# Reordered start and end of the sixteen-block pipeline: block 1's attention brought ahead of block 0's feed-forward, the first transpose moved to other PSUM banks, the last-but-one output store moved later

A Trainium2 kernel in raw Bass, reviewed for correctness before it was run.

## The reference

~~~python
import numpy as np
import jax
import jax.numpy as jnp
def _softmax(x, axis=-1):
    return jax.nn.softmax(x, axis=axis)
def _gelu(x):
    return jax.nn.gelu(x, approximate=True)
def _silu(x):
    return jax.nn.silu(x)
def _sigmoid(x):
    return jax.nn.sigmoid(x)
def _layernorm(x, axis=-1, eps=1e-05):
    m = jnp.mean(x, axis=axis, keepdims=True)
    v = jnp.var(x, axis=axis, keepdims=True)
    return (x - m) / jnp.sqrt(v + eps)
def _scatter_add(tgt, idx, src, axis=0):
    return tgt.at[idx].add(src)
def _segment_sum(src, seg, n):
    return jax.ops.segment_sum(src, seg, n)
kernel_name = 'mk_seq_postln_d1_jaxref_r4_d13f98'
def setup_inputs(seed: int=0):
    np.random.seed(seed)
    _w = jnp.asarray
    def _L0_attn_setup():
        import jax, jax.numpy as jnp
        import numpy as np
        NUM_HEADS = 32
        EPS = 1e-15
        key = jax.random.key(seed)
        k1, k2, k3, k4 = jax.random.split(key, 4)
        B, N, C = (8, 1024, 256)
        x = jax.random.normal(k1, (B, N, C), dtype=jnp.float32)
        qkv_weight = jax.random.normal(k2, (3 * C, C), dtype=jnp.float32) * C ** (-0.5)
        proj_weight = jax.random.normal(k3, (C, C), dtype=jnp.float32) * C ** (-0.5)
        proj_bias = jax.random.normal(k4, (C,), dtype=jnp.float32) * 0.01
        return {'x': x, 'qkv_weight': qkv_weight, 'proj_weight': proj_weight, 'proj_bias': proj_bias}
    _L0_attn_in = _L0_attn_setup()
    def _L0_ffn_setup():
        import jax, jax.numpy as jnp
        import numpy as np
        DIM = 256
        HIDDEN = 768
        SCALE = 1.0 / 127.0
        def _dequant(w_int, dtype):
            return w_int.astype(dtype) * jnp.asarray(SCALE, dtype)
        key = jax.random.key(seed)
        k_x, k_g, k_u, k_d = jax.random.split(key, 4)
        x = jax.random.normal(k_x, (4, 512, DIM), dtype=jnp.float32)
        w_gate = jax.random.randint(k_g, (HIDDEN, DIM), -127, 128, dtype=jnp.int32)
        w_up = jax.random.randint(k_u, (HIDDEN, DIM), -127, 128, dtype=jnp.int32)
        w_down = jax.random.randint(k_d, (DIM, HIDDEN), -127, 128, dtype=jnp.int32)
        return {'x': x, 'w_gate': w_gate, 'w_up': w_up, 'w_down': w_down}
    _L0_ffn_in = _L0_ffn_setup()
    _d = {'L0_attn_x': _L0_attn_in['x'], 'L0_attn_qkv_weight': _L0_attn_in['qkv_weight'], 'L0_attn_proj_weight': _L0_attn_in['proj_weight'], 'L0_attn_proj_bias': _L0_attn_in['proj_bias'], 'L0_ffn_w_gate': _L0_ffn_in['w_gate'], 'L0_ffn_w_up': _L0_ffn_in['w_up'], 'L0_ffn_w_down': _L0_ffn_in['w_down']}
    _x0 = _d['L0_attn_x']
    _d['L0_attn_x'] = jax.random.normal(jax.random.fold_in(jax.random.key(seed), 1), (16, 512, 256), dtype=_x0.dtype)
    del _x0
    return _d
def reference(L0_attn_x, L0_attn_qkv_weight, L0_attn_proj_weight, L0_attn_proj_bias, L0_ffn_w_gate, L0_ffn_w_up, L0_ffn_w_down):
    def _L0_attn_ref(x, qkv_weight, proj_weight, proj_bias):
        import jax, jax.numpy as jnp
        import numpy as np
        NUM_HEADS = 32
        EPS = 1e-15
        B, N, C = x.shape
        H = NUM_HEADS
        D = C // H
        qkv = jax.nn.relu(jnp.einsum('bnc,oc->bno', x, qkv_weight))
        qkv = qkv.reshape(B, N, 3, H, D)
        q, k, v = (qkv[:, :, 0], qkv[:, :, 1], qkv[:, :, 2])
        v_pad = jnp.concatenate([v, jnp.ones((B, N, H, 1), dtype=v.dtype)], axis=-1)
        vk = jnp.einsum('bnhe,bnhd->bhed', v_pad.astype(jnp.float32), k.astype(jnp.float32))
        vk_q = jnp.einsum('bhed,bnhd->bnhe', vk, q.astype(jnp.float32))
        proj_input = (vk_q[..., :D] / (vk_q[..., D:] + EPS)).astype(qkv.dtype)
        proj_input = proj_input.reshape(B, N, C)
        y = jnp.einsum('bnc,oc->bno', proj_input, proj_weight) + proj_bias
        return y
    def _L0_ffn_ref(x, w_gate, w_up, w_down):
        import jax, jax.numpy as jnp
        import numpy as np
        DIM = 256
        HIDDEN = 768
        SCALE = 1.0 / 127.0
        def _dequant(w_int, dtype):
            return w_int.astype(dtype) * jnp.asarray(SCALE, dtype)
        wg = _dequant(w_gate, x.dtype)
        wu = _dequant(w_up, x.dtype)
        wd = _dequant(w_down, x.dtype)
        gate = jnp.einsum('bsd,hd->bsh', x, wg)
        up = jnp.einsum('bsd,hd->bsh', x, wu)
        h = jax.nn.silu(gate) * up
        return jnp.einsum('bsh,dh->bsd', h, wd)
    x = L0_attn_x
    x = _layernorm(x + _L0_attn_ref(x, L0_attn_qkv_weight, L0_attn_proj_weight, L0_attn_proj_bias), axis=-1)
    x = _layernorm(x + _L0_ffn_ref(x, L0_ffn_w_gate, L0_ffn_w_up, L0_ffn_w_down), axis=-1)
    return x
_drawn_inputs = setup_inputs
def setup_inputs(seed=0):
    import zlib
    import numpy as np
    out = dict(_drawn_inputs(seed))
    spreads = {}
    factors = {'L0_attn_proj_bias': 4.639}
    for name, (base, spread) in spreads.items():
        noise = np.random.default_rng([zlib.crc32(name.encode()), seed]).standard_normal(out[name].shape)
        drawn = base * np.exp(spread * noise) if base else spread * noise
        out[name] = jnp.asarray(drawn.astype(out[name].dtype))
    for name, factor in factors.items():
        out[name] = (out[name] * factor).astype(out[name].dtype)
    return out
~~~

## The kernel before

This version passed the check below.

~~~python
from contextlib import ExitStack
import numpy as np
import concourse.bass as bass
from concourse import mybir
FP32 = mybir.dt.float32
FP32R = mybir.dt.float32r
INT32 = mybir.dt.int32
ALU = mybir.AluOpType
ACT = mybir.ActivationFunctionType
AX = mybir.AxisListType
P = 128
NB, TB = 16, 512
C = 256
HEADS, HD = 32, 8
HID = 768
KC = C // P
HH = HEADS // KC
NT = TB // P
NH = HID // P
BANK = 512
VW = P + 2
NW = P + HH
DEN_EPS = 1e-15
LN_EPS = 1e-5
WSCALE = float(np.float32(1.0 / 127.0))
class Stage:
    def __init__(self, sem, step=1):
        self.sem, self.step = sem, step
    def done(self, instruction):
        return instruction.then_inc(self.sem, self.step)
    def wait(self, engine, b):
        if not isinstance(b, int) or b >= 0:
            engine.wait_ge(self.sem, (b + 1) * self.step)
def build(nc, x, xT, q_w, kv_w, proj_w, bias, gate_w, up_w, down_w, shape_consts, out):
    ctx = ExitStack()
    with ctx:
        def sb(name, shape, dt=FP32):
            return ctx.enter_context(nc.sbuf_tensor(name, shape, dt))
        def stage(name, step=1):
            return Stage(ctx.enter_context(nc.semaphore(name)), step)
        def stages(name, n):
            return [stage(f"{name}{k}") for k in range(n)]
        consts = sb("consts", [P, 2 * P + HH])
        ident = consts[:, 0:P]
        hblock = consts[:, P:2 * P]
        hcol = consts[:, 2 * P:]
        bias_sb = sb("bias_sb", [P, C])
        ones_col = sb("ones_col", [P, 1])
        wq_raw, wkv_raw = sb("wq_raw", [P, KC, C]), sb("wkv_raw", [P, KC, 2 * C])
        wp_raw = sb("wp_raw", [P, KC, C])
        wg_raw = sb("wg_raw", [P, KC, HID], INT32)
        wu_raw = sb("wu_raw", [P, KC, HID], INT32)
        wd_raw = sb("wd_raw", [P, NH, C], INT32)
        wq_hi, wq_lo = sb("wq_hi", [P, KC, C], FP32R), sb("wq_lo", [P, KC, C], FP32R)
        wkv_hi, wkv_lo = sb("wkv_hi", [P, KC, 2 * C], FP32R), sb("wkv_lo", [P, KC, 2 * C], FP32R)
        wp_hi, wp_lo = sb("wp_hi", [P, KC, C], FP32R), sb("wp_lo", [P, KC, C], FP32R)
        wg_hi, wg_lo = sb("wg_hi", [P, KC, HID], FP32R), sb("wg_lo", [P, KC, HID], FP32R)
        wu_hi, wu_lo = sb("wu_hi", [P, KC, HID], FP32R), sb("wu_lo", [P, KC, HID], FP32R)
        wd_hi, wd_lo = sb("wd_hi", [P, NH, C], FP32R), sb("wd_lo", [P, NH, C], FP32R)
        lo_squares = sb("lo_squares", [P, 3])
        lo_flag = sb("lo_flag", [1, 1])
        xT_raw = sb("xT_raw", [P, KC, TB])
        xT_hi, xT_lo = sb("xT_hi", [P, KC, TB], FP32R), sb("xT_lo", [P, KC, TB], FP32R)
        x_raw = sb("x_raw", [P, NT * C])
        xb = sb("xb", [P, NT * C])
        qT, qT_first = sb("qT", [P, KC, TB]), sb("qT_first", [P, KC, TB])
        kv = sb("kv", [P, NT, 2 * KC, VW])
        vk = sb("vk", [P, KC, NW])
        den = sb("den", [P, NT, HEADS])
        rden = sb("rden", [P, NT, HEADS])
        att = sb("att", [P, NT, C])
        attT_hi, attT_lo = sb("attT_hi", [P, KC, TB], FP32R), sb("attT_lo", [P, KC, TB], FP32R)
        r1 = sb("r1", [P, NT, C])
        st1, mv1 = sb("st1", [P, NT, 6]), sb("mv1", [P, NT, 2])
        ve1, rstd1 = sb("ve1", [P, NT]), sb("rstd1", [P, NT])
        x1, x1_last = sb("x1", [P, NT, C]), sb("x1_last", [P, NT, C])
        x1T_hi, x1T_lo = sb("x1T_hi", [P, KC, TB], FP32R), sb("x1T_lo", [P, KC, TB], FP32R)
        silu = sb("silu", [P, 2, TB])
        h = sb("h", [P, NH, TB])
        lo_junk = h[:].rearrange("p j t -> p (j t)")[:, 0:KC * HID]
        h_hi, h_lo = sb("h_hi", [P, NH, TB], FP32R), sb("h_lo", [P, NH, TB], FP32R)
        r2 = sb("r2", [P, NT, C])
        st2, mv2 = sb("st2", [P, NT, 6]), sb("mv2", [P, NT, 2])
        ve2, rstd2 = sb("ve2", [P, NT]), sb("rstd2", [P, NT])
        out_sb, out_last = sb("out_sb", [P, NT, C]), sb("out_last", [P, NT, C])
        minus_half, ln_eps = sb("minus_half", [P, NT]), sb("ln_eps", [P, NT])
        gate_ps = [ctx.enter_context(nc.psum_tensor(f"gate_ps{n}", [P, BANK], FP32)) for n in range(2)]
        up_ps = [ctx.enter_context(nc.psum_tensor(f"up_ps{n}", [P, BANK], FP32)) for n in range(2)]
        abcd = ctx.enter_context(nc.psum_tensor("abcd_ps", [P, 4, BANK], FP32))
        A, B, CC, D = (abcd[:, n, :] for n in range(4))
        num_ps = abcd[:, :, 0:KC * NW].rearrange("p t (k n) -> p t k n", k=KC)
        wq_in, wkv_in, wp_in, wg_in, wu_in, wd_in = (stage(f"{n}_in", 16) for n in ("wq", "wkv", "wp", "wg", "wu", "wd"))
        consts_in, bias_in = stage("consts_in", 16), stage("bias_in", 16)
        wq_hi_ok, wq_lo_ok, wkv_hi_ok, wkv_lo_ok = (stage(f"{n}_ok") for n in ("wq_hi", "wq_lo", "wkv_hi", "wkv_lo"))
        w_hi_ok, wp_lo_ok, ffn_lo_ok = stage("w_hi_ok"), stage("wp_lo_ok"), stages("ffn_lo_ok", 3)
        squares_ok, flag_mm, flag_ok = stages("squares_ok", 3), stage("flag_mm"), stage("flag_ok")
        ones_ok, pool_consts_ok = stage("ones_ok"), stage("pool_consts_ok")
        xT_in, x_in, stored = stage("xT_in", 16), stage("x_in", 16), stage("stored", 16)
        xT_hi_ok, xT_lo_ok, xb_ok = stage("xT_hi_ok"), stage("xT_lo_ok"), stage("xb_ok")
        q_mm, q_ok = stages("q_mm", KC), stages("q_ok", KC)
        kv_mm, kv_ok = stages("kv_mm", NT), stages("kv_ok", NT)
        vk_mm, ksum_ok, vk_ok = stage("vk_mm"), stage("ksum_ok"), stage("vk_ok")
        num_mm, den_ok, rden_ok, att_ok = stage("num_mm"), stage("den_ok"), stage("rden_ok"), stage("att_ok")
        attT_mm, attT_hi_ok, attT_lo_ok = stages("attT_mm", KC), stages("attT_hi_ok", KC), stages("attT_lo_ok", KC)
        proj_mm, r1_ok = stages("proj_mm", 2), stages("r1_ok", 2)
        st1_ok, mv1_ok, ve1_ok, rstd1_ok, x1_ok = (stage(f"{n}_ok") for n in ("st1", "mv1", "ve1", "rstd1", "x1"))
        x1T_mm, x1T_hi_ok, x1T_lo_ok = stages("x1T_mm", KC), stages("x1T_hi_ok", KC), stages("x1T_lo_ok", KC)
        gate_mm, up_mm = stages("gate_mm", NH), stages("up_mm", NH)
        silu_ok, h_ok = stages("silu_ok", NH), stages("h_ok", NH)
        h_hi_ok, h_lo_ok = stages("h_hi_ok", NH), stages("h_lo_ok", NH)
        down_mm, r2_ok = stages("down_mm", 2), stages("r2_ok", 2)
        st2_ok, mv2_ok, ve2_ok, rstd2_ok, out_ok = (stage(f"{n}_ok") for n in ("st2", "mv2", "ve2", "rstd2", "out"))
        st2_pair, mv2_pair, ve2_pair = stages("st2_pair", 2), stages("mv2_pair", 2), stages("ve2_pair", 2)
        rstd2_pair, out_pair = stages("rstd2_pair", 2), stages("out_pair", 2)
        def f32(tile):
            return tile.bitcast(FP32)
        block = ctx.enter_context(nc.Block())
        @block.sync
        def _(sp):
            def load_xT(b):
                xT_lo_ok.wait(sp, b - 1)
                xT_in.done(sp.dma_start(xT_raw[:], xT[b]))
            def step(n):
                any_n = not isinstance(n, int)
                if any_n or n + 1 < NB:
                    load_xT(n + 1)
                if any_n or n >= 2:
                    out_ok.wait(sp, n - 2)
                    stored.done(sp.dma_start(out[n - 2], out_sb[:].rearrange("p t c -> p (t c)")))
                    stored.wait(sp, n - 2)
                if any_n or n < NB:
                    xb_ok.wait(sp, n - 1)
                    x_in.done(sp.dma_start(x_raw[:], x[n]))
            load_xT(0)
            wq_in.done(sp.dma_start(wq_raw[:], q_w))
            wkv_in.done(sp.dma_start(wkv_raw[:], kv_w))
            consts_in.done(sp.dma_start(consts[:], shape_consts))
            x_in.done(sp.dma_start(x_raw[:], x[0]))
            bias_in.done(sp.dma_start(bias_sb[:], bias.partition_broadcast(P)))
            wp_in.done(sp.dma_start(wp_raw[:], proj_w))
            load_xT(1)
            wg_in.done(sp.dma_start(wg_raw[:], gate_w))
            wu_in.done(sp.dma_start(wu_raw[:], up_w))
            wd_in.done(sp.dma_start(wd_raw[:], down_w))
            step(1)
            with sp.Fori(2, NB - 1) as n:
                step(n)
            step(NB - 1)
            step(NB)
            for n in range(2):
                out_pair[n].wait(sp, 0)
                halves = slice(n * 2 * C, (n + 1) * 2 * C)
                stored.done(sp.dma_start(out[NB - 1][:, halves],
                                         out_last[:, 2 * n:2 * n + 2, :].rearrange("p t c -> p (t c)")))
            sp.wait_ge(stored.sem, 16 * (NB + 1))
        @block.gpsimd
        def _(pool):
            nc.gpsimd.memset(ln_eps[:], LN_EPS)
            pool_consts_ok.done(nc.gpsimd.memset(minus_half[:], -0.5))
            def rstd(b, mv, mv_ok, ve, ve_ok, rs, rs_ok, tiles=slice(0, NT)):
                mv_ok.wait(pool, b)
                ve_ok.done(nc.gpsimd.tensor_tensor(ve[:, tiles], mv[:, tiles, 1], ln_eps[:, tiles], ALU.add))
                ve_ok.wait(pool, b)
                rs_ok.done(nc.gpsimd.tensor_tensor(rs[:, tiles], ve[:, tiles], minus_half[:, tiles], ALU.pow))
            def rstd_1(b):
                rstd(b, mv1, mv1_ok, ve1, ve1_ok, rstd1, rstd1_ok)
            def rstd_2(b):
                rstd(b, mv2, mv2_ok, ve2, ve2_ok, rstd2, rstd2_ok)
            def xT_lo_of(b):
                xT_hi_ok.wait(pool, b)
                xT_lo_ok.done(nc.gpsimd.tensor_tensor(xT_lo[:], xT_raw[:], f32(xT_hi[:]), ALU.subtract))
            def xb_of(b):
                x_in.wait(pool, b)
                r1_ok[1].wait(pool, b - 1)
                xb_ok.done(nc.gpsimd.tensor_tensor(
                    xb[:].rearrange("p (t c) -> p t c", t=NT), x_raw[:].rearrange("p (t c) -> p t c", t=NT),
                    bias_sb[:].unsqueeze(1).to_broadcast([P, NT, C]), ALU.add))
            wq_hi_ok.wait(pool, 0)
            wq_lo_ok.done(nc.gpsimd.tensor_tensor(wq_lo[:], wq_raw[:], f32(wq_hi[:]), ALU.subtract))
            pool_consts_ok.wait(pool, 0)
            bias_in.wait(pool, 0)
            xb_of(0)
            rstd_1(0)
            with pool.Fori(1, NB - 1) as i:
                xT_lo_of(i + 1)
                xb_of(i)
                rstd_1(i)
                rstd_2(i - 1)
            xb_of(NB - 1)
            rstd_1(NB - 1)
            rstd_2(NB - 2)
            for n in range(2):
                rstd(0, mv2, mv2_pair[n], ve2, ve2_pair[n], rstd2, rstd2_pair[n], slice(2 * n, 2 * n + 2))
        @block.scalar
        def _(act):
            def relu(dst, src, ok):
                ok.done(nc.scalar.activation(dst, src, ACT.Relu))
            def rounded(dst, src, ok):
                ok.done(nc.scalar.activation(dst, src, ACT.Copy))
            def silu_of(b, *blocks):
                for j in blocks:
                    gate_mm[j].wait(act, b)
                    silu_ok[j].done(nc.scalar.activation(silu[:, j % 2, :], gate_ps[j % 2][:], ACT.Silu, scale=WSCALE))
            def h_hi_of(b, *blocks):
                for j in blocks:
                    h_ok[j].wait(act, b)
                    rounded(h_hi[:, j, :], h[:, j, :], h_hi_ok[j])
            def xT_hi_of(b):
                xT_in.wait(act, b)
                kv_mm[NT - 1].wait(act, b - 1)
                rounded(xT_hi[:], xT_raw[:], xT_hi_ok)
            def q_relu(b, banks=(CC, D), dst=qT):
                for k in range(KC):
                    q_mm[k].wait(act, b)
                    relu(dst[:, k, :], banks[k], q_ok[k])
            def kv_relu(t, b, bank):
                kv_mm[t].wait(act, b)
                relu(kv[:, t, :, 0:P], bank.rearrange("p (n c) -> p n c", c=P), kv_ok[t])
            def T_hi_of(b, T_mm, T_hi, T_hi_ok, banks):
                for k in range(KC):
                    T_mm[k].wait(act, b)
                    rounded(T_hi[:, k, :], banks[k], T_hi_ok[k])
            def attT_hi_of(b):
                T_hi_of(b, attT_mm, attT_hi, attT_hi_ok, (A, B))
            def x1T_hi_of(b):
                T_hi_of(b, x1T_mm, x1T_hi, x1T_hi_ok, (CC, D))
            nc.scalar.preload_act_table(ACT.Silu)
            wq_in.wait(act, 0)
            rounded(wq_hi[:], wq_raw[:], wq_hi_ok)
            wkv_in.wait(act, 0)
            rounded(wkv_hi[:], wkv_raw[:], wkv_hi_ok)
            q_relu(0, dst=qT_first)
            for t in range(NT):
                kv_relu(t, 0, (A, B)[t % 2])
            xT_hi_of(1)
            q_relu(1, (gate_ps[0][:], gate_ps[1][:]))
            kv_relu(0, 1, up_ps[0][:])
            kv_relu(1, 1, up_ps[1][:])
            attT_hi_of(0)
            kv_relu(2, 1, gate_ps[0][:])
            kv_relu(3, 1, gate_ps[1][:])
            for n, lo in enumerate((wg_lo, wu_lo, wd_lo)):
                ffn_lo_ok[n].wait(act, 0)
                if n:
                    squares_ok[n - 1].wait(act, 0)
                squares_ok[n].done(nc.scalar.activation(
                    lo_junk, f32(lo[:]).rearrange("p a b -> p (a b)"), ACT.Square, accum_out=lo_squares[:, n:n + 1]))
            x1T_hi_of(0)
            def step(i, qkv=True):
                silu_of(i - 1, 0)
                if qkv:
                    xT_hi_of(i + 1)
                h_hi_of(i - 1, 0)
                silu_of(i - 1, 1)
                h_hi_of(i - 1, 1)
                silu_of(i - 1, 2, 3)
                h_hi_of(i - 1, 2, 3)
                attT_hi_of(i)
                silu_of(i - 1, 4, 5)
                h_hi_of(i - 1, 4, 5)
                if qkv:
                    q_relu(i + 1)
                    kv_relu(0, i + 1, A)
                    kv_relu(1, i + 1, B)
                x1T_hi_of(i)
                if qkv:
                    kv_relu(2, i + 1, A)
                    kv_relu(3, i + 1, B)
            with act.Fori(1, NB - 1) as i:
                step(i)
            step(NB - 1, qkv=False)
            silu_of(NB - 1, 0)
            for j in range(NH):
                if j + 1 < NH:
                    silu_of(NB - 1, j + 1)
                h_hi_of(NB - 1, j)
        @block.vector
        def _(dve):
            def rounded(hi, raw, ok, n=0):
                ok.done(nc.vector.tensor_copy(hi, raw))
                ok.wait(dve, n)
            def minus_hi(lo, raw, hi):
                return nc.vector.tensor_tensor(lo, raw, f32(hi), ALU.subtract)
            def h_of(b, *blocks):
                for j in blocks:
                    silu_ok[j].wait(dve, b)
                    up_mm[j].wait(dve, b)
                    h_ok[j].done(nc.vector.scalar_tensor_tensor(
                        out=h[:, j, :], in0=up_ps[j % 2][:], scalar=WSCALE, in1=silu[:, j % 2, :],
                        op0=ALU.mult, op1=ALU.mult))
            def h_lo_of(b, *blocks):
                for j in blocks:
                    h_hi_ok[j].wait(dve, b)
                    h_lo_ok[j].done(minus_hi(h_lo[:, j, :], h[:, j, :], h_hi[:, j, :]))
            def xT_lo_of(b):
                xT_hi_ok.wait(dve, b)
                xT_lo_ok.done(minus_hi(xT_lo[:], xT_raw[:], xT_hi[:]))
            def vk_of(b):
                vk_mm.wait(dve, b)
                vkv = A[:, 0:KC * VW].rearrange("p (k n) -> p k n", k=KC)
                nc.vector.tensor_tensor(vk[:, :, 0:P], vkv[:, :, 0:P],
                                        hblock.unsqueeze(1).to_broadcast([P, KC, P]), ALU.mult)
                vk_ok.done(nc.vector.tensor_tensor(vk[:, :, P:NW], vkv[:, :, P:P + 1].to_broadcast([P, KC, HH]),
                                                   hcol.unsqueeze(1).to_broadcast([P, KC, HH]), ALU.mult))
            def att_of(b):
                num_mm.wait(dve, b)
                den_ok.done(nc.vector.tensor_scalar(
                    den[:].rearrange("p t (k n) -> p t k n", k=KC), num_ps[:, :, :, P:NW], DEN_EPS, None, ALU.add))
                den_ok.wait(dve, b)
                rden_ok.done(nc.vector.reciprocal(rden[:], den[:]))
                rden_ok.wait(dve, b)
                for t in range(NT):
                    last = nc.vector.tensor_tensor(
                        att[:, t, :].rearrange("p (k n e) -> p k n e", k=KC, e=HD),
                        num_ps[:, t, :, 0:P].rearrange("p k (n e) -> p k n e", e=HD),
                        rden[:, t, :].rearrange("p (k n) -> p k n", k=KC).unsqueeze(3).to_broadcast([P, KC, HH, HD]),
                        ALU.mult)
                att_ok.done(last)
            def T_lo_of(b, T_hi_ok, T_lo_ok, T_hi, T_lo, banks):
                for k in range(KC):
                    T_hi_ok[k].wait(dve, b)
                    T_lo_ok[k].done(minus_hi(T_lo[:, k, :], banks[k], T_hi[:, k, :]))
            def attT_lo_of(b):
                T_lo_of(b, attT_hi_ok, attT_lo_ok, attT_hi, attT_lo, (A, B))
            def x1T_lo_of(b):
                T_lo_of(b, x1T_hi_ok, x1T_lo_ok, x1T_hi, x1T_lo, (CC, D))
            def pair(tile, n):
                return tile[:, 2 * n:2 * n + 2, :].rearrange("p t c -> p (t c)")
            def stats(st, r, n, ok=None):
                for t in (2 * n, 2 * n + 1):
                    last = nc.vector.bn_stats(st[:, t, :], r[:, t, :])
                if ok:
                    ok.done(last)
            def aggregated(st, mv, ok, tiles=range(NT)):
                for t in tiles:
                    last = nc.vector.bn_aggr(mv[:, t, :], st[:, t, :])
                ok.done(last)
            def r1_of(b):
                xb_ok.wait(dve, b)
                for n in range(2):
                    proj_mm[n].wait(dve, b)
                    r1_ok[n].done(nc.vector.tensor_tensor(pair(r1, n), (CC, D)[n],
                                                          xb[:, n * 2 * C:(n + 1) * 2 * C], ALU.add))
                    r1_ok[n].wait(dve, b)
                    stats(st1, r1, n, st1_ok if n else None)
            def r2_add(b, n, x1_of_b):
                down_mm[n].wait(dve, b)
                r2_ok[n].done(nc.vector.scalar_tensor_tensor(
                    out=pair(r2, n), in0=(A, B)[n], scalar=WSCALE, in1=pair(x1_of_b, n), op0=ALU.mult, op1=ALU.add))
            def normed(dst, r, mv, rs, ok, tiles=range(NT)):
                for t in tiles:
                    last = nc.vector.tensor_scalar(dst[:, t, :], r[:, t, :], mv[:, t, 0:1], rs[:, t:t + 1],
                                                   ALU.subtract, ALU.mult)
                ok.done(last)
            def x1_of(b, dst):
                rstd1_ok.wait(dve, b)
                normed(dst, r1, mv1, rstd1, x1_ok)
            def out_of(b):
                rstd2_ok.wait(dve, b)
                normed(out_sb, r2, mv2, rstd2, out_ok)
            xT_in.wait(dve, 0)
            xT_hi_ok.done(nc.vector.tensor_copy(xT_hi[:], xT_raw[:]))
            xT_lo_of(0)
            wkv_hi_ok.wait(dve, 0)
            wkv_lo_ok.done(minus_hi(wkv_lo[:], wkv_raw[:], wkv_hi[:]))
            nc.vector.memset(kv[:, :, :, P:VW], 1.0)
            ones_ok.done(nc.vector.memset(ones_col[:], 1.0))
            wp_in.wait(dve, 0)
            rounded(wp_hi[:], wp_raw[:], w_hi_ok, 0)
            wp_lo_ok.done(minus_hi(wp_lo[:], wp_raw[:], wp_hi[:]))
            wg_in.wait(dve, 0)
            rounded(wg_hi[:], wg_raw[:], w_hi_ok, 1)
            ffn_lo_ok[0].done(minus_hi(wg_lo[:], wg_raw[:], wg_hi[:]))
            xT_lo_of(1)
            consts_in.wait(dve, 0)
            vk_of(0)
            wu_in.wait(dve, 0)
            rounded(wu_hi[:], wu_raw[:], w_hi_ok, 2)
            ffn_lo_ok[1].done(minus_hi(wu_lo[:], wu_raw[:], wu_hi[:]))
            att_of(0)
            attT_lo_of(0)
            wd_in.wait(dve, 0)
            rounded(wd_hi[:], wd_raw[:], w_hi_ok, 3)
            ffn_lo_ok[2].done(minus_hi(wd_lo[:], wd_raw[:], wd_hi[:]))
            r1_of(0)
            st1_ok.wait(dve, 0)
            aggregated(st1, mv1, mv1_ok)
            x1_of(0, x1)
            flag_mm.wait(dve, 0)
            flag_ok.done(nc.vector.reduce_sum(lo_flag[:], up_ps[0][0:1, 0:3], AX.X))
            x1T_lo_of(0)
            with dve.Fori(1, NB - 1) as i:
                h_of(i - 1, 0)
                h_lo_of(i - 1, 0)
                vk_of(i)
                h_of(i - 1, 1)
                h_lo_of(i - 1, 1)
                att_of(i)
                h_of(i - 1, 2, 3)
                h_lo_of(i - 1, 2, 3)
                attT_lo_of(i)
                h_of(i - 1, 4, 5)
                h_lo_of(i - 1, 4, 5)
                r1_of(i)
                st1_ok.wait(dve, i)
                r2_add(i - 1, 0, x1)
                aggregated(st1, mv1, mv1_ok)
                r2_ok[0].wait(dve, i - 1)
                stats(st2, r2, 0)
                r2_add(i - 1, 1, x1)
                r2_ok[1].wait(dve, i - 1)
                stats(st2, r2, 1, st2_ok)
                st2_ok.wait(dve, i - 1)
                x1_of(i, x1)
                aggregated(st2, mv2, mv2_ok)
                out_of(i - 1)
                x1T_lo_of(i)
            i = NB - 1
            h_of(i - 1, 0)
            h_lo_of(i - 1, 0)
            vk_of(i)
            h_of(i - 1, 1)
            h_lo_of(i - 1, 1)
            att_of(i)
            h_of(i - 1, 2, 3)
            h_lo_of(i - 1, 2, 3)
            attT_lo_of(i)
            h_of(i - 1, 4, 5)
            h_lo_of(i - 1, 4, 5)
            r1_of(i)
            st1_ok.wait(dve, i)
            aggregated(st1, mv1, mv1_ok)
            x1_of(i, x1_last)
            r2_add(i - 1, 0, x1)
            x1T_lo_of(i)
            r2_ok[0].wait(dve, i - 1)
            stats(st2, r2, 0)
            r2_add(i - 1, 1, x1)
            r2_ok[1].wait(dve, i - 1)
            stats(st2, r2, 1, st2_ok)
            st2_ok.wait(dve, i - 1)
            aggregated(st2, mv2, mv2_ok)
            stored.wait(dve, i - 2)
            out_of(i - 1)
            i = NB
            h_of(i - 1, 0)
            for j in range(NH):
                if j + 1 < NH:
                    h_of(i - 1, j + 1)
                h_lo_of(i - 1, j)
            for n in range(2):
                tiles = range(2 * n, 2 * n + 2)
                r2_add(i - 1, n, x1_last)
                r2_ok[n].wait(dve, i - 1)
                stats(st2, r2, n, st2_pair[n])
                st2_pair[n].wait(dve, 0)
                aggregated(st2, mv2, mv2_pair[n], tiles)
            for n in range(2):
                rstd2_pair[n].wait(dve, 0)
                normed(out_last, r2, mv2, rstd2, out_pair[n], range(2 * n, 2 * n + 2))
        @block.tensor
        def _(pe):
            mm = nc.tensor.matmul
            flag = pe.alloc_register("ffn_weights_need_lo")
            def add_up(dst, pairs, start=True, stop=True):
                for n, (lhsT, rhs) in enumerate(pairs):
                    last = mm(dst, lhsT, rhs, start=start and n == 0, stop=stop and n == len(pairs) - 1)
                return last
            def q_of(b, banks=(CC, D), free=None):
                for k in range(KC):
                    o = slice(k * P, (k + 1) * P)
                    if free:
                        free[k].wait(pe, b - 1)
                    add_up(banks[k], [(wq_hi[:, c, o], xt[:, c, :]) for c in range(KC) for xt in (xT_hi, xT_lo)],
                           stop=False)
                    if isinstance(b, int) and b == 0 and k == 0:
                        wq_lo_ok.wait(pe, 0)
                    q_mm[k].done(add_up(banks[k], [(wq_lo[:, c, o], xT_hi[:, c, :]) for c in range(KC)], start=False))
            def kv_of(t, b, bank):
                tok = slice(t * P, (t + 1) * P)
                kv_mm[t].done(add_up(bank, [p for c in range(KC) for p in (
                    (xT_lo[:, c, tok], wkv_hi[:, c, :]),
                    (xT_hi[:, c, tok], wkv_hi[:, c, :]),
                    (xT_hi[:, c, tok], wkv_lo[:, c, :]))]))
            def vk_of(b):
                kv_ok[NT - 1].wait(pe, b)
                for k in range(KC):
                    vk_mm_last = add_up(A[:, k * VW:(k + 1) * VW],
                                        [(kv[:, t, k, 0:P], kv[:, t, KC + k, :]) for t in range(NT)])
                vk_mm.done(vk_mm_last)
            def num_of(b, q=qT):
                vk_ok.wait(pe, b)
                q_ok[KC - 1].wait(pe, b)
                for t in range(NT):
                    for k in range(KC):
                        last = mm(abcd[:, t, k * NW:(k + 1) * NW], q[:, k, t * P:(t + 1) * P], vk[:, k, :],
                                  start=True, stop=True)
                num_mm.done(last)
            def transposed(src, banks, mms):
                for k in range(KC):
                    for t in range(NT):
                        last = nc.tensor.transpose(banks[k][:, t * P:(t + 1) * P], src[:, t, k * P:(k + 1) * P], ident)
                    mms[k].done(last)
            def attT_of(b):
                att_ok.wait(pe, b)
                transposed(att, (A, B), attT_mm)
            def x1T_of(b, src):
                x1_ok.wait(pe, b)
                transposed(src, (CC, D), x1T_mm)
            def proj_of(b):
                attT_lo_ok[KC - 1].wait(pe, b)
                for t in range(NT):
                    tok = slice(t * P, (t + 1) * P)
                    last = add_up((CC, D)[t // 2][:, (t % 2) * C:(t % 2 + 1) * C], [p for c in range(KC) for p in (
                        (attT_lo[:, c, tok], wp_hi[:, c, :]),
                        (attT_hi[:, c, tok], wp_hi[:, c, :]),
                        (attT_hi[:, c, tok], wp_lo[:, c, :]))])
                    if t % 2:
                        proj_mm[t // 2].done(last)
            def gate_up(b, *blocks):
                for j in blocks:
                    if j == 0:
                        x1T_lo_ok[KC - 1].wait(pe, b)
                    if j >= 2:
                        h_ok[j - 2].wait(pe, b)
                    o = slice(j * P, (j + 1) * P)
                    gate_hi, up_hi, gate_lo, up_lo = (
                        [(w[:, c, o], x1T[:, c, :]) for c in range(KC) for x1T in (x1T_hi, x1T_lo)]
                        for w in (wg_hi, wu_hi, wg_lo, wu_lo))
                    gate, up = gate_ps[j % 2][:], up_ps[j % 2][:]
                    add_up(gate, gate_hi[:-1], stop=False)
                    add_up(up, up_hi[:-1], stop=False)
                    with pe.If_ne(flag, 0):
                        add_up(gate, gate_lo, start=False, stop=False)
                        add_up(up, up_lo, start=False, stop=False)
                    gate_mm[j].done(add_up(gate, gate_hi[-1:], start=False))
                    up_mm[j].done(add_up(up, up_hi[-1:], start=False))
            def down_of(b, tiles=range(NT)):
                for t in tiles:
                    tok = slice(t * P, (t + 1) * P)
                    dst = (A, B)[t // 2][:, (t % 2) * C:(t % 2 + 1) * C]
                    for j in range(NH):
                        if t == 0:
                            h_lo_ok[j].wait(pe, b)
                        if j == NH - 1:
                            with pe.If_ne(flag, 0):
                                add_up(dst, [(part[:, jj, tok], wd_lo[:, jj, :]) for jj in range(NH)
                                             for part in (h_hi, h_lo)], start=False, stop=False)
                        last = add_up(dst, [(h_hi[:, j, tok], wd_hi[:, j, :]), (h_lo[:, j, tok], wd_hi[:, j, :])],
                                      start=j == 0, stop=j == NH - 1)
                    if t % 2:
                        down_mm[t // 2].done(last)
            def last_part(i):
                down_of(i - 1)
                xT_lo_ok.wait(pe, i + 1)
                q_of(i + 1, free=r1_ok)
                for t in range(2):
                    r2_ok[t].wait(pe, i - 1)
                    kv_of(t, i + 1, (A, B)[t])
                q_ok[KC - 1].wait(pe, i + 1)
                x1T_of(i, x1)
                for t in range(2, NT):
                    kv_ok[t - 2].wait(pe, i + 1)
                    kv_of(t, i + 1, (A, B)[t % 2])
            def middle_part(i):
                gate_up(i - 1, 1)
                num_of(i)
                gate_up(i - 1, 2, 3)
                attT_of(i)
                gate_up(i - 1, 4, 5)
                proj_of(i)
            wq_hi_ok.wait(pe, 0)
            xT_lo_ok.wait(pe, 0)
            q_of(0)
            wkv_lo_ok.wait(pe, 0)
            for t in range(NT):
                kv_ok[t % 2].wait(pe, 0 if t >= 2 else -1)
                kv_of(t, 0, (A, B)[t % 2])
            ones_ok.wait(pe, 0)
            vk_of(0)
            xT_lo_ok.wait(pe, 1)
            q_of(1, (gate_ps[0][:], gate_ps[1][:]))
            num_of(0, qT_first)
            kv_of(0, 1, up_ps[0][:])
            kv_of(1, 1, up_ps[1][:])
            consts_in.wait(pe, 0)
            attT_of(0)
            q_ok[0].wait(pe, 1)
            kv_of(2, 1, gate_ps[0][:])
            wp_lo_ok.wait(pe, 0)
            proj_of(0)
            q_ok[1].wait(pe, 1)
            kv_of(3, 1, gate_ps[1][:])
            vk_of(1)
            squares_ok[2].wait(pe, 0)
            flag_mm.done(mm(up_ps[0][0:1, 0:3], ones_col[:], lo_squares[:], start=True, stop=True))
            x1T_of(0, x1)
            flag_ok.wait(pe, 0)
            pe.reg_load(flag, lo_flag[:].bitcast(INT32))
            gate_up(0, 0)
            middle_part(1)
            last_part(1)
            with pe.Fori(2, NB - 1) as i:
                gate_up(i - 1, 0)
                vk_of(i)
                middle_part(i)
                last_part(i)
            i = NB - 1
            gate_up(i - 1, 0)
            vk_of(i)
            middle_part(i)
            down_of(i - 1, range(0, NT - 1))
            x1T_of(i, x1_last)
            down_of(i - 1, range(NT - 1, NT))
            gate_up(i, *range(NH))
            r2_ok[1].wait(pe, i - 1)
            down_of(i)
def kernel(L0_attn_x, L0_attn_qkv_weight, L0_attn_proj_weight, L0_attn_proj_bias,
           L0_ffn_w_gate, L0_ffn_w_up, L0_ffn_w_down):
    import concourse.bacc as bacc
    from concourse.bass_utils import run_bass_kernel_spmd
    def blocks(w):
        w = np.asarray(w)
        return np.ascontiguousarray(w.T.reshape(w.shape[1] // P, P, w.shape[0]).transpose(1, 0, 2))
    x = np.ascontiguousarray(np.asarray(L0_attn_x))
    head = np.arange(P) // HD
    arrays = {
        "x_tok": x.reshape(NB, P, NT * C),
        "x_chan": np.ascontiguousarray(x.reshape(NB, P, NT, KC, P).transpose(0, 4, 3, 2, 1)).reshape(NB, P, KC, TB),
        "w_q": blocks(np.asarray(L0_attn_qkv_weight)[:C]),
        "w_kv": blocks(np.asarray(L0_attn_qkv_weight)[C:]),
        "w_proj": blocks(L0_attn_proj_weight),
        "b_proj": np.asarray(L0_attn_proj_bias),
        "w_gate": blocks(L0_ffn_w_gate),
        "w_up": blocks(L0_ffn_w_up),
        "w_down": blocks(L0_ffn_w_down),
        "shape_consts": np.concatenate([np.eye(P), head[:, None] == head[None, :], head[:, None] == np.arange(HH)],
                                       axis=1).astype(np.float32),
    }
    nc = bacc.Bacc("TRN2", target_bir_lowering=False, num_devices=1)
    args = [nc.dram_tensor(n, a.shape, mybir.dt.from_np(a.dtype), kind="ExternalInput").ap() for n, a in arrays.items()]
    out = nc.dram_tensor("out", (NB, P, NT * C), FP32, kind="ExternalOutput").ap()
    build(nc, *args, out)
    result = run_bass_kernel_spmd(nc, [arrays], core_ids=[0])
    return result.results[0]["out"].reshape(x.shape)
~~~

## The change

The change shortens the pipeline's fill and drain. In the prologue, block 1's `vk_of` and `num_of` run before block 0's gate and up products, and its `att_of` before `h_of(0, 0)`. Block 0's `x1` transpose moves to `gate_ps[1]` and `up_ps[1]`, so that banks A to D can hold block 1's numerators. At the end, VectorE computes the first two hidden blocks of the last batch before it normalises block 14, so that TensorE is not kept waiting for `h_ok`.

~~~diff
--- before.py
+++ after.py
@@ -221,10 +221,10 @@
                     T_mm[k].wait(act, b)
                     rounded(T_hi[:, k, :], banks[k], T_hi_ok[k])
             def attT_hi_of(b):
                 T_hi_of(b, attT_mm, attT_hi, attT_hi_ok, (A, B))
-            def x1T_hi_of(b):
-                T_hi_of(b, x1T_mm, x1T_hi, x1T_hi_ok, (CC, D))
+            def x1T_hi_of(b, banks=(CC, D)):
+                T_hi_of(b, x1T_mm, x1T_hi, x1T_hi_ok, banks)
             nc.scalar.preload_act_table(ACT.Silu)
             wq_in.wait(act, 0)
             rounded(wq_hi[:], wq_raw[:], wq_hi_ok)
             wkv_in.wait(act, 0)
@@ -244,9 +244,9 @@
                 if n:
                     squares_ok[n - 1].wait(act, 0)
                 squares_ok[n].done(nc.scalar.activation(
                     lo_junk, f32(lo[:]).rearrange("p a b -> p (a b)"), ACT.Square, accum_out=lo_squares[:, n:n + 1]))
-            x1T_hi_of(0)
+            x1T_hi_of(0, (gate_ps[1][:], up_ps[1][:]))
             def step(i, qkv=True):
                 silu_of(i - 1, 0)
                 if qkv:
                     xT_hi_of(i + 1)
@@ -321,10 +321,10 @@
                     T_hi_ok[k].wait(dve, b)
                     T_lo_ok[k].done(minus_hi(T_lo[:, k, :], banks[k], T_hi[:, k, :]))
             def attT_lo_of(b):
                 T_lo_of(b, attT_hi_ok, attT_lo_ok, attT_hi, attT_lo, (A, B))
-            def x1T_lo_of(b):
-                T_lo_of(b, x1T_hi_ok, x1T_lo_ok, x1T_hi, x1T_lo, (CC, D))
+            def x1T_lo_of(b, banks=(CC, D)):
+                T_lo_of(b, x1T_hi_ok, x1T_lo_ok, x1T_hi, x1T_lo, banks)
             def pair(tile, n):
                 return tile[:, 2 * n:2 * n + 2, :].rearrange("p t c -> p (t c)")
             def stats(st, r, n, ok=None):
                 for t in (2 * n, 2 * n + 1):
@@ -384,19 +384,14 @@
             ffn_lo_ok[2].done(minus_hi(wd_lo[:], wd_raw[:], wd_hi[:]))
             r1_of(0)
             st1_ok.wait(dve, 0)
             aggregated(st1, mv1, mv1_ok)
+            vk_of(1)
             x1_of(0, x1)
             flag_mm.wait(dve, 0)
             flag_ok.done(nc.vector.reduce_sum(lo_flag[:], up_ps[0][0:1, 0:3], AX.X))
-            x1T_lo_of(0)
-            with dve.Fori(1, NB - 1) as i:
-                h_of(i - 1, 0)
-                h_lo_of(i - 1, 0)
-                vk_of(i)
-                h_of(i - 1, 1)
-                h_lo_of(i - 1, 1)
-                att_of(i)
+            x1T_lo_of(0, (gate_ps[1][:], up_ps[1][:]))
+            def second_part(i):
                 h_of(i - 1, 2, 3)
                 h_lo_of(i - 1, 2, 3)
                 attT_lo_of(i)
                 h_of(i - 1, 4, 5)
@@ -414,8 +409,21 @@
                 x1_of(i, x1)
                 aggregated(st2, mv2, mv2_ok)
                 out_of(i - 1)
                 x1T_lo_of(i)
+            att_of(1)
+            for j in range(2):
+                h_of(0, j)
+                h_lo_of(0, j)
+            second_part(1)
+            with dve.Fori(2, NB - 1) as i:
+                h_of(i - 1, 0)
+                h_lo_of(i - 1, 0)
+                vk_of(i)
+                h_of(i - 1, 1)
+                h_lo_of(i - 1, 1)
+                att_of(i)
+                second_part(i)
             i = NB - 1
             h_of(i - 1, 0)
             h_lo_of(i - 1, 0)
             vk_of(i)
@@ -439,14 +447,14 @@
             r2_ok[1].wait(dve, i - 1)
             stats(st2, r2, 1, st2_ok)
             st2_ok.wait(dve, i - 1)
             aggregated(st2, mv2, mv2_ok)
-            stored.wait(dve, i - 2)
-            out_of(i - 1)
             i = NB
-            h_of(i - 1, 0)
+            h_of(i - 1, 0, 1)
+            stored.wait(dve, i - 3)
+            out_of(i - 2)
             for j in range(NH):
-                if j + 1 < NH:
+                if j >= 1 and j + 1 < NH:
                     h_of(i - 1, j + 1)
                 h_lo_of(i - 1, j)
             for n in range(2):
                 tiles = range(2 * n, 2 * n + 2)
@@ -503,11 +511,11 @@
                     mms[k].done(last)
             def attT_of(b):
                 att_ok.wait(pe, b)
                 transposed(att, (A, B), attT_mm)
-            def x1T_of(b, src):
+            def x1T_of(b, src, banks=(CC, D)):
                 x1_ok.wait(pe, b)
-                transposed(src, (CC, D), x1T_mm)
+                transposed(src, banks, x1T_mm)
             def proj_of(b):
                 attT_lo_ok[KC - 1].wait(pe, b)
                 for t in range(NT):
                     tok = slice(t * P, (t + 1) * P)
@@ -561,11 +569,14 @@
                 x1T_of(i, x1)
                 for t in range(2, NT):
                     kv_ok[t - 2].wait(pe, i + 1)
                     kv_of(t, i + 1, (A, B)[t % 2])
-            def middle_part(i):
+            def first_part(i):
+                gate_up(i - 1, 0)
+                vk_of(i)
                 gate_up(i - 1, 1)
                 num_of(i)
+            def middle_part(i):
                 gate_up(i - 1, 2, 3)
                 attT_of(i)
                 gate_up(i - 1, 4, 5)
                 proj_of(i)
@@ -584,31 +595,30 @@
             kv_of(0, 1, up_ps[0][:])
             kv_of(1, 1, up_ps[1][:])
             consts_in.wait(pe, 0)
             attT_of(0)
-            q_ok[0].wait(pe, 1)
-            kv_of(2, 1, gate_ps[0][:])
+            for t in range(2, NT):
+                q_ok[t - 2].wait(pe, 1)
+                kv_of(t, 1, gate_ps[t - 2][:])
             wp_lo_ok.wait(pe, 0)
             proj_of(0)
-            q_ok[1].wait(pe, 1)
-            kv_of(3, 1, gate_ps[1][:])
             vk_of(1)
+            r1_ok[1].wait(pe, 0)
+            num_of(1)
             squares_ok[2].wait(pe, 0)
             flag_mm.done(mm(up_ps[0][0:1, 0:3], ones_col[:], lo_squares[:], start=True, stop=True))
-            x1T_of(0, x1)
+            x1T_of(0, x1, (gate_ps[1][:], up_ps[1][:]))
             flag_ok.wait(pe, 0)
             pe.reg_load(flag, lo_flag[:].bitcast(INT32))
-            gate_up(0, 0)
+            gate_up(0, 0, 1)
             middle_part(1)
             last_part(1)
             with pe.Fori(2, NB - 1) as i:
-                gate_up(i - 1, 0)
-                vk_of(i)
+                first_part(i)
                 middle_part(i)
                 last_part(i)
             i = NB - 1
-            gate_up(i - 1, 0)
-            vk_of(i)
+            first_part(i)
             middle_part(i)
             down_of(i - 1, range(0, NT - 1))
             x1T_of(i, x1_last)
             down_of(i - 1, range(NT - 1, NT))
~~~

## The check

The check is the build for the chip, then a run in the instruction-level simulator with its race detector on. The run must end, and the outputs must be finite and agree with the reference within bounds. The ways it can end:

A. it passes
B. a data race: two accesses to the same memory (SBUF, PSUM or DRAM) that nothing orders, a PSUM bank conflict among them
C. a semaphore race: a wait that different increments can meet, or an increment or clear that is not ordered with a wait and can change what the wait sees
D. deadlock or hang: instructions wait on each other for ever, whether the build finds the cycle, the simulator stops, or the run times out
E. NaN or inf turns up in an output or on the way
F. wrong values: finite, but they differ from the reference by more than the check allows
G. a read of memory that was never written or still holds another tile's data, or an access out of bounds
H. the build refuses the kernel: no space, an operand or instruction that the hardware rules do not allow, or a check of the builder such as low-precision accumulation
I. the chip stops the program with an error

## The review, before the run

**Borrowed banks for the first transpose (riskiest).** `x1T_of(0, x1, (gate_ps[1][:], up_ps[1][:]))` overwrites two banks last filled by `kv_of(3, 1, …)` and `kv_of(1, 1, …)`.
- Their readers are `kv_relu(3, 1)` and `kv_relu(1, 1)` on ScalarE. `vk_of(1)` has already waited `kv_ok[NT - 1]` ≥ 2, and `kv_relu(3, 1)` is the later of the two.
- ScalarE, VectorE and TensorE all pass the same bank pair.
- The next writer is `gate_up(0, 0, 1)`. Block j=1 has no wait of its own, but j=0 waits `x1T_lo_ok[KC - 1]`. That follows both VectorE subtractions, and each of those waited `x1T_hi_ok[k]` from ScalarE. Both readers are finished.
- `up_ps[0]` holds the flag sum. `flag_ok.wait(pe, 0)` precedes `gate_up`.
- `gate_ps[0]` was last read by `kv_relu(2, 1)`, also before `kv_ok[3]`.

**Early `num_of(1)` over A to D.**
- A: read by `vk_of(1)` on VectorE and covered by `vk_ok` ≥ 2.
- B: read for block 0's `attT`. `proj_of(0)` waited `attT_lo_ok[1]`.
- CC and D: read by `r1_of(0)` and covered by the new `r1_ok[1].wait(pe, 0)`. `r1_ok[0]` comes earlier in the same VectorE stream.
- Until `attT_of(1)` waits `att_ok` ≥ 2, TensorE writes only gate and up banks, so `att_of(1)` reads undisturbed numerators.
- `vk`, `qT` and `att`: for `vk` and `att`, `num_of(0)` and `attT_of(0)` precede the matmuls that release the new writers. `q_relu(2)` follows `q_mm` of block 2, issued after `num_of(1)`.

**Moved `kv_of(2, 1)` and `kv_of(3, 1)`.** Each waits `q_ok[t - 2]` ≥ 2, so the q bank it replaces has been read. The kv rows they lead to were read by `vk_of(0)`, earlier on TensorE. `xT_hi` is replaced only after `kv_mm[3]` reaches 2.

**Deadlock in the prologue.**
- TensorE: `proj_of(0)`, `vk_of(1)`, `num_of(1)`, flag, `x1T_of(0)`, `gate_up(0, 0, 1)`.
- VectorE: `r1_of(0)`, `vk_of(1)`, `x1_of(0)`, flag sum, `x1T_lo_of(0)`, `att_of(1)`, `h_of(0, 0)`.
- ScalarE: `kv_relu(3, 1)`, three squares, `x1T_hi_of(0)`, `silu_of(0, 0)`.
- Every wait points to something earlier in this combined order. `gate_up(0, 2)` needs `h_ok[0]`, which comes after `att_of(1)`, whose numerators are already issued.

**Trip counts.** VectorE runs `second_part(1)`, then 2 to 14 in the loop, then 15. TensorE runs 1 unrolled, 2 to 14, then 15. `vk_ok`, `num_mm`, `att_ok` and `x1T_mm` still rise once per batch. `first_part` and `middle_part` together give the old steady-state order.

**End of VectorE.**
- With `i = NB`, `stored.wait(dve, i - 3)` is index 13, a threshold of 224, and `out_of(i - 2)` is block 14. Both equal the old values.
- `h_of(15, 0, 1)` needs `silu_ok[1]` and `up_mm[1]`. ScalarE issues `silu_of(15, 1)` before its first `h_hi_of`, and `gate_up(15, 1)` needs no `h_ok`, so there is no cycle.
- The guard `j >= 1 and j + 1 < NH` supplies blocks 2 to 5 exactly once.
- `rstd2_ok` for 14 depends on `mv2_ok`, already signalled by `aggregated`.
- `r2`, `mv2` and `rstd2` are overwritten only after `out_of(14)` on VectorE. Pool's pair writes wait `mv2_pair`, which comes later still.
- SyncE still counts 15 + 2 = 17 stores.

**Other points.** `h` doubles as `lo_junk`, but `h_of(0, 0)` waits `silu_ok[0]`, after all three squares on ScalarE. Both borrowed banks are [128, 512] fp32, the same as CC and D. The transposes and `start=True` matmuls write every column later read. The arithmetic is unchanged.

The least trusted place is `gate_up(0, 0, 1)` over the borrowed banks, since j=1 relies on the wait made for j=0. That wait is sufficient.

A 0.93, B 0.03, C 0.01, D 0.01, E 0.002, F 0.008, G 0.003, H 0.005, I 0.002.

Forecast: A.

## The result

The version passed the check.

## Which parts matter

Each of these was run through the same check:

- the change without its part at lines 225 to 248 (from `def x1T_hi_of(b):`) of the kernel before: passed the check

## Why

The whole change passed the check. With the ScalarE part left out (`x1T_hi_of` and its call for block 0), it also passed. The orders below are read from the code, and no run isolates any one of them.

**Numerators of block 1 in A to D.** `num_of(1)` now runs before block 0's feed-forward.
- `num_of` waits `vk_ok` for index 1, so `vk_of(1)` has finished reading A.
- `proj_of(0)` waited `attT_lo_ok[KC - 1]`, which frees B.
- `r1_of(0)` must have read CC and D. `r1_ok[1].wait(pe, 0)` states that. It also follows from the `vk_ok` wait, since VectorE passes `r1_ok[n].wait(dve, b)` before it reaches `vk_of(1)`.
- From there until `attT_of(1)` waits `att_ok`, TensorE writes only gate and up banks.

**Why the transpose had to leave CC and D.** On VectorE, `att_of(1)` stands after `x1T_lo_of(0, …)`. Had TensorE kept CC and D for `x1T_of(0, x1, …)`, the transposes would have overwritten token tiles 2 and 3 of the numerators before `att_of(1)` read them, giving wrong values in block 1 (not run).

**The borrowed banks.**
- `vk_of(1)` on TensorE waited `kv_ok[NT - 1]`, so both ReLU readers of `gate_ps[1]` and `up_ps[1]` are done.
- `gate_up(0, 0, 1)` writes them again only after the `x1T_lo_ok[KC - 1]` wait at j=0. That wait follows VectorE's subtractions, and through `x1T_hi_ok` ScalarE's reads.

**The run with ScalarE reverted.** There, ScalarE rounds CC and D into `x1T_hi`, while TensorE and VectorE use `gate_ps[1]` and `up_ps[1]`. Those reads come after `num_of(1)` in TensorE order. They come before `att_of(1)`, because VectorE first waits `x1T_hi_ok`. So they are ordered, and the banks hold finite, written data.

The values survive because VectorE forms `minus_hi(T_lo[:, k, :], banks[k], T_hi[:, k, :])`: the low part is the true transpose minus whatever the high part is. `gate_up` multiplies the high weights by both parts, so their sum still stands for x1. The cost is accuracy: a larger low part is rounded to fp32r, in block 0 only. The pass shows that this stays within the bounds; by how much is not shown.

The reverse slip, VectorE left on CC and D, would make the two parts sum to the contents of CC and D, hence wrong values (not run).

**Place of `vk_of(1)` on VectorE.** TensorE's order is `num_of(1)`, then the matmul that raises `flag_mm`. VectorE's is `vk_of(1)`, then `flag_mm.wait(dve, 0)`. Had `vk_of(1)` stayed in the loop, after the flag wait, TensorE would wait in `num_of(1)` for `vk_ok`, and VectorE would wait for a `flag_mm` that comes later on TensorE: a deadlock (not run).

**The moved store wait.** With `i = NB`, `stored.wait(dve, i - 3)` is index 13, threshold 224, as before. Leaving `i - 2` would ask for 240, fifteen stores. The fifteenth is block 14's, issued only after `out_ok.wait(sp, n - 2)`, and that count is raised by the `out_of` standing after the wait: a deadlock (not run).

No run shows whether the change saves time, and none leaves out the explicit `r1_ok[1]` wait, which by the order above is implied.

## On a chip

The simulator pass leaves open how closely the chip's fp32r rounding, on which the high and low split rests, matches the simulator's, and whether the reorder gains time; nothing shown settles either. The Trainium skill's page "PSUM — Partial Sum Buffer" says that two engines meeting in one bank and quadrant raise an error and can spoil data, so the bank hand-overs must hold on silicon as well. In the code they rest on semaphores raised by the producing or reading instructions.

## The review in hindsight

The forecast was right. What decided it was the combined prologue order, with "Every wait points to something earlier in this combined order", together with the bank by bank owners of A to D and of the borrowed pair. The place it trusted least, `gate_up(0, 0, 1)`, is held by the j=0 wait, as it said.

Two points were thinner than they could be. It credits CC and D to "the new `r1_ok[1].wait(pe, 0)`", though `vk_ok` at index 1 already implies it through VectorE's order.

It also lists "ScalarE, VectorE and TensorE all pass the same bank pair" without asking what a mismatch would do. The run with ScalarE reverted passed, so agreement on ScalarE's side is not needed for this check. The subtraction in `T_lo_of` shows why: up to rounding, the low part absorbs whatever finite value the high part holds.

## What to carry to other kernels

When work is brought forward in a prologue, write out each engine's new order and check that every wait has its increment earlier in the combined order, then list for each PSUM bank the last reader and the wait that covers it. When a statement moves past a change of a loop variable, recompute its semaphore thresholds as numbers. In a high/low split whose low part is source minus high, a wrong source for the high part can still pass a tolerance check, as the run with ScalarE reverted did, so check by reading that all engines name the same bank.
